# A change to a kernel

A Trainium2 kernel in raw Bass. Each change is traced through the code before it is run; then its result is given, and at the end why.

## The inputs

From the reference program:

~~~python
kernel_name = 'mk_gps_d2_gnn_r16_015d8a'
~~~

The reference program's inputs, by name, type and shape:

~~~text
x: float32 [6250, 256]
src: int32 [100000]
dst: int32 [100000]
edge_weight: float32 [100000]
L0_gnn_W1: float32 [256, 512]
L0_gnn_b1: float32 [512]
L0_gnn_W2: float32 [512, 256]
L0_gnn_b2: float32 [256]
L0_mix_Wq: float32 [256, 256]
L0_mix_Wk: float32 [256, 256]
L0_mix_Wv: float32 [256, 256]
L0_mix_Wm: float32 [256, 256]
L0_mix_W1: float32 [512, 512]
L0_mix_W2: float32 [512, 256]
L0_mix_g1: float32 [256]
L0_mix_b1: float32 [256]
L0_mix_g2: float32 [256]
L0_mix_b2: float32 [256]
L0_ffn_router_w: float32 [32, 256]
L0_ffn_router_b: float32 [32]
L0_ffn_W1: float32 [32, 256, 64]
L0_ffn_b1: float32 [32, 64]
L0_ffn_W2: float32 [32, 64, 256]
L0_ffn_b2: float32 [32, 256]
L1_gnn_weight: float32 [256, 256]
L1_mix_Wq: float32 [4, 256, 256]
L1_mix_Wk: float32 [4, 256, 256]
L1_mix_Wv: float32 [4, 256, 256]
L1_mix_Wo: float32 [4, 256, 256]
L1_mix_bo: float32 [4, 256]
L1_mix_ln1_g: float32 [4, 256]
L1_mix_ln1_b: float32 [4, 256]
L1_mix_W1: float32 [4, 256, 1024]
L1_mix_b1: float32 [4, 1024]
L1_mix_W2: float32 [4, 1024, 256]
L1_mix_b2: float32 [4, 256]
L1_mix_ln2_g: float32 [4, 256]
L1_mix_ln2_b: float32 [4, 256]
L1_ffn_router_w1: float32 [256, 128]
L1_ffn_router_b1: float32 [128]
L1_ffn_router_w2: float32 [128, 6]
L1_ffn_router_b2: float32 [6]
L1_ffn_expert_w1: float32 [6, 256, 256]
L1_ffn_expert_b1: float32 [6, 256]
L1_ffn_expert_w2: float32 [6, 256, 256]
L1_ffn_expert_b2: float32 [6, 256]
L1_ffn_expert_w3: float32 [6, 256, 256]
L1_ffn_expert_b3: float32 [6, 256]
~~~

## The kernel

This version passes the check below. Parts that the changes do not touch are left out, as marked.

~~~python
from contextlib import ExitStack
import concourse.bass as bass
from concourse import mybir
from concourse.alu_op_type import AluOpType as ALU
F32 = mybir.dt.float32
BF16 = mybir.dt.bfloat16
I32 = mybir.dt.int32
U32 = mybir.dt.uint32
ACT = mybir.ActivationFunctionType
AX = mybir.AxisListType
N, D, E = 6250, 256, 100000
T = 125
NT = N // T
CH = 2 * T
NC = N // CH
NP = (NC + 1) // 2
P = 128
EM = E // P
EC = EM + 1
# ... lines 20 to 23 left out
NS = 2 * NG
HEADS, DH = 8, 32
LAYERS = 4
NEXP, HEXP = 32, 64
NEXP1 = 6
EPS = 1e-5
ATT_EPS = 1e-6
SCALE = DH ** -0.25
LOWEST = -3.0e38
ROUND = 12582912.0
GUESS = 0x5F3759DF
# ... lines 35 to 39 left out
RSQRT = ["var", "bits", "half", "guess"] + [f"newton{n}{x}" for n in range(3) for x in "abc"]
# ... lines 41 to 59 left out
BESIDE = 3
# ... lines 61 to 63 left out
def named(now, *names):
    return [(x, now) for x in names]
C0_PE = (named(0, "h0") + named(1, "hT") + named(0, "h1") + named(1, "a0") + named(0, "o0", "h2") + named(1, "a1")
         + named(0, "o1", "h3") + named(1, "g") + named(0, "o2", "h4", "o3", "h5") + named(1, "zT")
         + named(0, "o4", "h6") + named(1, "logit") + named(0, "o5", "h7") + named(1, "oneT") + named(0, "o6", "out"))
C0_ACT = (named(0, "h0") + named(1, "hT") + named(0, "h1") + named(1, "a0") + named(0, "h2") + named(1, "a1")
# ... lines 70 to 80 stand in the diff
NX = (2 * N + NEXP1 * (TILE - 1)) // TILE
X_PE = named(2, "turn") + named(1, "a") + named(0, "b") + named(-1, "c")
X_ACT = named(2, "turn") + named(1, "a") + named(0, "b")
# ... lines 84 to 89 stand in the diff
        for j in range(-2, total + 1):
            for name, later in names:
                if 0 <= j + later < total:
                    self.count[name, j + later] = len(self.count) + 1
    def done(self, name, j):
        return self.sem, self.count[name, j]
    def add(self, name, j):
        self.made += 1
        assert self.count[name, j] == self.made, (name, j)
        return self.sem, 1
    def end(self):
        return self.sem, len(self.count)
# ... lines 102 to 118 left out
        self.sem, self.base, self.names, self.ahead = sem, {}, {}, {}
        self.phase, self.next, self.begun = None, 0, 0
        at = 0
# ... lines 122 to 128 left out
    def done(self, phase, stage, i, s=1):
        names, early = self.names[phase], self.ahead[phase]
        if stage in early:
            if first(i):
                return self.sem, self.base[phase] + 2 * early.index(stage) + s + 1
            i = i - 1
        at = self.base[phase] + 2 * len(early) + 2 * names.index(stage) + s + 1
        return self.sem, i * (2 * len(names)) + at
    def add(self, phase, stage, slots, s=None):
        names, early = self.names[phase], self.ahead[phase]
        n = 2 if s is None else 3 - len(slots)
        if self.phase != phase:
            self.phase, self.next, self.begun = phase, 0, 0
        if self.begun < 2 * len(early):
            assert early[self.begun // 2] == stage, stage
            self.begun += n
            return self.sem, n
        skipped = 0
        if stage not in early and len(slots) == 1:
            while names[self.next // 2] in early:
                self.next += 2
                skipped += 2
        assert names[self.next // 2] == stage and (self.next % 2 if s else not self.next % 2), stage
        self.next += n
        if stage not in early and len(slots) == 1 and set(names[self.next // 2:]) <= set(early):
            skipped += 2 * len(names) - self.next
            self.next = 2 * len(names)
        self.next %= 2 * len(names)
        return self.sem, n + skipped
# ... lines 158 to 162 left out
    def done(self, phase, i, s):
        before = self.phases.index(phase) * (NP - s)
        return self.sems[s], 16 * i + 16 * (before + 1)
# ... lines 166 to 180 left out
def pairs_late(engine, body, then=None):
# ... lines 182 to 200 left out
def build(nc, a, out):
    ctx = ExitStack()
    with ctx:
        def sb(name, shape, dt=F32):
            return ctx.enter_context(nc.sbuf_tensor("sb_" + name, shape, dt))
        def sem(name):
            return ctx.enter_context(nc.semaphore(name))
        def dram(name, shape, dt=F32):
            return nc.dram_tensor("scratch_" + name, shape, dt).ap()
        xn0_d, r_d, x2_d, xn1_d, q0_d = (dram(n, [N, D]) for n in ("xn0", "r", "x2", "xn1", "q0"))
        zs_d = dram("zs", [NEXP1 * CAP, D])
# ... lines 212 to 214 left out
        def tiles(x):
            return x.rearrange("(t p) n -> p t n", p=T)
        state_all = sb("STATE", [128, NT * (D + 1)])
        free_all = sb("FREE", [128, NT * (D + 1)])
        SUM = [x[0:T, :].rearrange("p (t n) -> p t n", n=D + 1) for x in (state_all, free_all)]
        XM = SUM[0][:, :, 0:D]
        work = {n: sb("work_" + n, [128, 2, 512]) for n in ("XC", "ZT", "QT", "KT", "TM", "FT", "QF")}
        VT = sb("VT", [T, 2, 2, 2, 129])
        HT = sb("HT", [128, 2, 8, CH])
        W0 = sb("W0", [128, 2048])
        W1 = sb("W1", [128, 4096])
        rows = sb("rows", [128, RING, D + 1])
        onehot = work["TM"][:, :, :].rearrange("p s n -> p (s n)")[:, 0:RING * T].rearrange("p (u n) -> p u n", n=T)
        srec = sb("srec", [128, NS, 2])
# ... lines 229 to 234 stand in the diff
        blocks = sb("blocks", [128, 128])
        iota_t = sb("iota_t", [128, T])
        iota_b = sb("iota_b", [P, NT])
        iota32 = sb("iota32", [T, NEXP])
# ... lines 239 to 243 left out
        rowR, rowS = sb("rowR", [T, NEXP]), sb("rowS", [T, NEXP1])
        STAT, MV = sb("STAT", [T, 2, 2, 6]), sb("MV", [T, 2, 2, 2])
        RV, RY, RT = (sb(n, [T, 2, 2]) for n in ("RV", "RY", "RT"))
        DN = sb("DN", [T, 2, 16])
        KM = sb("KM", [128, 2, 2])
        NM, NEG, AL, RUN = (sb(n, [128, 2]) for n in ("NM", "NEG", "AL", "RUN"))
        LG, OH = sb("LG", [T, 2, 2, NEXP]), sb("OH", [T, 2, 2, NEXP])
        MX, IXF = sb("MX", [T, 2, 2, 8]), sb("IXF", [T, 2, 2, 8])
        IX = sb("IX", [T, 2, 2, 8], U32)
        LM, GD, GA, GB = (sb(n, [T, 2, 2]) for n in ("LM", "GD", "GA", "GB"))
        DG, DY, DT = (sb(n, [T, NT]) for n in ("DG", "DY", "DT"))
# ... lines 255 to 261 left out
        col_at, at = {}, 0
        for name, source in vectors.items():
# ... lines 264 to 270 left out
        def col(name, n):
            return cols[:, col_at[name] + n:col_at[name] + n + 1]
        def tok(b, s):
            return b[0:T, s, :].rearrange("p (t n) -> p t n", t=2)
        def feat(b, s):
            return b[:, s, 0:2 * CH].rearrange("p (k n) -> p k n", k=2)
        XC, ZT, QT, KT, TM = ([tok(work[n], s) for s in range(2)] for n in ("XC", "ZT", "QT", "KT", "TM"))
        ZB = [tok(work["TM"], s) for s in range(2)]
        FT, QF, PF = ([feat(work[n], s) for s in range(2)] for n in ("FT", "QF", "XC"))
# ... lines 280 to 285 left out
        bank = [ctx.enter_context(nc.psum_tensor(f"bank{n}", [128, 512], F32)) for n in range(8)]
        PA, PB, PC = ([bank[3 * s + n] for s in range(2)] for n in range(3))
        PSUMS = bank[6:8]
        def ptok(b):
            return b[0:T, :].rearrange("p (t n) -> p t n", t=2)
        def pfeat(b):
            return b[:, 0:2 * CH].rearrange("p (k n) -> p k n", k=2)
# ... lines 293 to 298 left out
        w1_gnn = part(W0, 0, 2, D)
# ... lines 300 to 313 left out
        bexp1 = W1[0:NEXP1, 512 * NEXP1:512 * NEXP1 + D]
        w1_rh, w1_router = part(W0, 512, 2, 128), part(W0, 768, 1, NEXP1)
        spare, taken = srec[:, :, :].rearrange("p t c -> p (t c)"), [0]
        def carve(n, of=128):
# ... lines 318 to 331 stand in the diff
        ended, began, chosen = (carve(NX, NEXP1) for _ in range(3))
        exp_row, real, tile_in = (carve(NX, 1) for _ in range(3))
        exp_of, in_of = (carve(NX, 1).bitcast(I32) for _ in range(2))
        BIAS = carve(4 * XRING).rearrange("p (q m u b) -> p q m u b", q=XRING, m=2, u=1)
# ... lines 336 to 341 left out
        GY = [HT[0:T, :, :, :].rearrange("p s b n -> p (s b n)")[:, 4 * D * q:4 * D * (q + 1)]
# ... lines 343 to 346 left out
        pos = [xs(3).bitcast(U32), free_all[:, 8192:8192 + EC].bitcast(U32)]
        rec = [xs(4, 2), free_all[:, 8192 + EC:8192 + 3 * EC]]
        assert 7 * EC <= 8192
        keyf, blk, is_b, scan, rank, start, lane, tmp = (state_all[:, n * EC:(n + 1) * EC] for n in range(8))
# ... lines 351 to 358 left out
        def transfers(name, phases):
            return Transfers([sem(f"{name}_{s}") for s in range(2)], phases)
# ... lines 361 to 366 left out
        f_stored = transfers("f_stored", ["A0"])
        k_stored = transfers("k_stored", ["B0"])
# ... lines 369 to 375 stand in the diff
        xn1_read, x2_read, z_scattered = ([sem(f"{n}_{s}") for s in range(2)] for n in
                                          ("xn1_read", "x2_read", "z_scattered"))
        tile_loaded, y_stored = ([sem(f"{n}_{q}") for q in range(XRING)] for n in ("tile_loaded", "y_stored"))
        y_gathered = [sem(f"y_gathered_{q}") for q in range(YRING)]
# ... lines 380 to 383 left out
        ROUTE_STEPS = ["tiles", "whole", "began", "ended", "done", "begun", "chosen", "row", "real", "in", "rel", "in0",
                       "last", "exp_of", "in_of"]
        def route(step):
            return route_step, ROUTE_STEPS.index(step) + 1
        xn0_loaded, r_loaded, x2_stored, xn1_stored = ([sem(f"{n}_{s}") for s in range(2)] for n in
# ... lines 389 to 391 left out
        weights_loaded = {p: sem("weights_" + p.replace(".", "_")) for p in PHASES}
# ... lines 393 to 405 left out
        scattered = [[sem(f"scattered_{e}_{h}") for h in range(FLYING)] for e in range(2)]
        def all_scattered(e):
# ... lines 408 to 413 stand in the diff
        group_added = sem("group_added")
        agg_zeroed = sem("agg_zeroed")
        sums_zeroed = sem("sums_zeroed")
        degree_step = sem("degree_step")
        def wait(engine, mark):
            engine.wait_ge(*mark)
        def hold(engine):
            engine.nop(nofuse=True)
# ... lines 422 to 463 left out
        CHUNKS = ((slice(0, FIRST_COLUMNS), slice(FIRST_COLUMNS, EC)), (slice(0, EC),))
# ... lines 465 to 470 left out
        def _(sp):
# ... lines 472 to 587 left out
            for n in range(LAYERS):
# ... lines 589 to 605 left out
                def load_b1(i, slots, phase=f"B1.{n}"):
                    for s in slots:
                        if not first(i):
                            wait(sp, pe_done.done(phase, "att", i - 1, s))
                        sp.dma_start(QF[s], qT_d[bass.ds(2 * i + s, 1), :, :]
                                     .rearrange("u p (k n) -> p (u k) n", k=2)).then_inc(q_loaded.sems[s], 16)
                pairs_late(sp, load_b1, load_for_next)
# ... lines 613 to 636 stand in the diff
            def by_tile(x):
                return x.rearrange("(t p u) n -> p t (u n)", p=128, u=2)
            def load_tile(t):
                at = sp.value_load(in_of[0:1, t:t + 1], min_val=0, max_val=NEXP1 * CAP_TILES - 1)
                sp.dma_start(XB[t % XRING].rearrange("p u n -> p (u n)").rearrange("p (t n) -> p t n", t=1),
                             by_tile(zs_d)[:, bass.ds(at, 1), :]).then_inc(tile_loaded[t % XRING], 16)
# ... lines 643 to 660 left out
        def _(pool):
            def made(ins):
                ins.then_inc(consts_made, 1)
# ... lines 664 to 707 left out
            def gather(e, table, t):
                pool.wait_ge(row_free, e * NS + t + 1)
                nc.gpsimd.indirect_dma_start(
                    out=rows[:, t % RING, 0:D], out_offset=None, in_=table,
                    in_offset=bass.IndirectOffsetOnAxis(
                        ap=row_of[:, t:t + 1].bitcast(U32), axis=0)).then_inc(gathered[t % RING], 16)
# ... lines 714 to 727 left out
            ahead_of = NS // BESIDE
            for t in range(NS):
                gather(0, xn0_d, t)
                if t % BESIDE == BESIDE - 1:
# ... lines 732 to 737 stand in the diff
            pool.wait_ge(row_free, RING + NS)
# ... lines 739 to 743 left out
            pool.wait_ge(srec_taken, 8)
# ... lines 745 to 758 stand in the diff
                for e in range(NEXP1):
                    nc.gpsimd.indirect_dma_start(
                        out=zs_d, out_offset=bass.IndirectOffsetOnAxis(ap=pad_rows[:, h, e:e + 1], axis=0),
                        in_=zero_rows, in_offset=None).then_inc(pads_scattered, 16)
# ... lines 763 to 766 left out
            for j in range(NC):
                if j >= YRING:
                    pool.wait_ge(gate_added, 4 * (j - YRING + 1))
                    hold(pool)
                for t in range(2):
# ... lines 772 to 778 stand in the diff
            def move(dst, source, func=ACT.Copy, **k):
                return nc.scalar.activation(dst, source, func, **k)
            act.wait_ge(consts_turned, 1)
            move(cols[:], PC[0][:, 0:n_cols]).then_inc(consts_turned, 1)
            move(w0_router[:], PC[0][:, 128:128 + 2 * NEXP].rearrange("p (k e) -> p k e", k=2)).then_inc(consts_turned, 1)
            act.wait_ge(consts_turned, 3)
            act.wait_ge(consts_made, 19)
            def body_a0(i, slots):
                for s in slots:
                    wait(act, pe_done.done("A0", "zT", i, s))
                    if not first(i):
                        wait(act, f_stored.done("A0", i - 1, s))
                    move(FT[s], pfeat(PA[s])).then_inc(*act_done.add("A0", "zT", slots, s))
# ... lines 792 to 861 left out
            for n in range(LAYERS):
# ... lines 863 to 869 left out
                def body_a1(i, slots, after, phase=f"A1.{n}", n=n, begin=begin_a1):
# ... lines 871 to 889 left out
                    for s in slots:
# ... lines 891 to 893 left out
                        move(QF[s], pfeat(PB[s])).then_inc(*act_done.add(phase, "qT", slots, s))
# ... lines 895 to 898 left out
                def body_b1(i, slots, phase=f"B1.{n}", n=n):
                    for s in slots:
                        wait(act, pe_done.done(phase, "zT", i, s))
                        for k in range(2):
                            ins = move(FT[s][:, k, :], pfeat(PB[s])[:, k, :], ACT.Identity,
                                       bias=col("ln2_b", 2 * n + k), scale=col("ln2_g", 2 * n + k))
                        ins.then_inc(*act_done.add(phase, "zT", slots, s))
                    for p in range(4):
                        for s in slots:
                            wait(act, pe_done.done(phase, f"h{p}", i, s))
                            for b in range(2):
                                ins = move(HT[:, s, 2 * p + b, :], pfeat((PB, PC)[p % 2][s])[:, b, :], ACT.Gelu,
                                           bias=col("up_b", 8 * n + 2 * p + b))
                            ins.then_inc(*act_done.add(phase, f"h{p}", slots, s))
# ... lines 913 to 935 stand in the diff
            def relu_tile(t, stage, into, source, m):
                wait(act, x_pe.done(stage, t))
                for b in range(2):
                    ins = move(into[t % 2][:, b, :], whole(source[t % 2])[:, b, :], ACT.Relu,
                               bias=BIAS[:, t % XRING, m, 0, b:b + 1])
                ins.then_inc(*x_act.add(stage, t))
            for b in range(-2, NX + 1):
                if b + 2 < NX:
                    wait(act, x_pe.done("turn", b + 2))
                    move(XT[b % 2], whole(PA[b % 2])).then_inc(*x_act.add("turn", b + 2))
                if 0 <= b + 1 < NX:
                    wait(act, x_dve.done("bias", b + 1))
# ... lines 948 to 951 left out
        def _(dve):
            def self_wait(phase, stage, i, s=1):
                wait(dve, dve_done.done(phase, stage, i, s))
            def rsqrt(v, y, t, half_bits, mark):
                mark(1, nc.vector.tensor_scalar(y.bitcast(I32), v.bitcast(I32), 1, None, ALU.arith_shift_right))
                mark(2, nc.vector.tensor_scalar(v, v, -0.5, None, ALU.mult))
                mark(3, nc.vector.tensor_scalar(y.bitcast(I32), y.bitcast(I32), -1, half_bits, ALU.mult, ALU.add))
                for n in range(3):
                    mark(4 + 3 * n, nc.vector.tensor_tensor(t, y, y, ALU.mult))
                    mark(5 + 3 * n, nc.vector.tensor_tensor(t, t, v, ALU.mult))
                    mark(6 + 3 * n, nc.vector.scalar_tensor_tensor(y, t, 1.5, y, ALU.add, ALU.mult))
# ... lines 963 to 987 left out
            def normed(s, dst, x, t):
                return nc.vector.tensor_scalar(dst[:, t, :], x[:, t, :], MV[:, s, t, 0:1], RY[:, s, t:t + 1],
                                               ALU.subtract, ALU.mult)
# ... lines 991 to 1414 left out
                    nc.vector.tensor_copy(IXF[:, s, :, :], IX[:, s, :, :]).then_inc(*c0_dve.add("argf", c))
# ... lines 1416 to 1551 left out
            clear(nc.vector.memset(P8, -1.0))
            clear(nc.vector.tensor_scalar(CAPS, iota32[:, 0:8], float(CAP), None, ALU.mult))
            for h in range(2):
                clear(nc.vector.tensor_scalar(pad_from[:, h, :], iota_b[:, 0:NEXP1], float(CAP), 128.0 * h,
# ... lines 1556 to 1646 stand in the diff
                ins.then_inc(route_step, 1)
                counts[0] += 1
# ... lines 1649 to 1654 left out
            step("tiles", nc.vector.tensor_scalar(tilesT, COUNTST, 1.0 / TILE, (TILE - 1) / (2.0 * TILE),
                                                  ALU.mult, ALU.add))
            step("whole", nc.vector.tensor_scalar(tilesT, tilesT, ROUND, ROUND, ALU.add, ALU.subtract))
            nc.vector.tensor_tensor(pad_at, pad_from, COUNTS.rearrange("p (u e) -> p u e", u=1)
                                    .to_broadcast([128, 2, NEXP1]), ALU.add).then_inc(pads_ready, 1)
# ... lines 1660 to 1664 left out
            step("done", nc.vector.tensor_scalar(ended, iota_t[0:NEXP1, 0:NX], endedT[0:NEXP1, :], None, ALU.is_ge))
# ... lines 1666 to 1676 left out
            def place_results():
# ... lines 1678 to 1687 left out
                place(nc.vector.tensor_copy(Y_AT, POSF))
            place_results()
            biases = cols[:, col_at["exp1_b1"]:col_at["exp1_b1"] + 4 * NEXP1]\
                .rearrange("p (m e b) -> p m e b", m=2, e=NEXP1)
# ... lines 1692 to 1697 stand in the diff
                    wait(dve, x_pe.done("ab"[m], t - 2))
                nc.vector.tensor_copy(WX[m][t % 2].rearrange("p k (u n) -> p u k n", u=1),
                                      w1_exp[m][:, bass.ds(of_tile[t], 1), :, :]).then_inc(*x_dve.add(f"w{m}", t))
            for b in range(-2, NX + 1):
                t = b + 2
                if t < NX:
# ... lines 1704 to 1707 left out
                    nc.vector.tensor_copy(BIAS[:, t % XRING], biases[:, :, bass.ds(e, 1), :])\
                        .then_inc(*x_dve.add("bias", t))
# ... lines 1710 to 1718 left out
            for j in range(NC):
                dve.wait_ge(y_gathered[j % YRING], 64 * (j // YRING + 1))
                for k in range(2):
                    for t in range(2):
# ... lines 1723 to 1729 stand in the diff
            def turn_tok(dst, source, n=2):
                for k in range(n):
                    for t in range(2):
                        ins = nc.tensor.transpose(dst[:, k, T * t:T * t + T], source[:, t, 128 * k:128 * k + 128],
                                                  ident[0:T, 0:T])
                return ins
            def tokens(dst, source, w, k0=0, k1=2, begin=True, end=True):
                for k in range(k0, k1):
                    for t in range(2):
                        ins = nc.tensor.matmul(dst[:, t, :], source[:, k, T * t:T * t + T], w[:, k, :],
                                               start=(begin and k == k0 and t == 0), stop=(end and k == k1 - 1),
                                               skip_group_check=True)
                return ins
# ... lines 1743 to 2088 left out
                pairs_next(pe, begin_b1, body_b1)
            enter_c1(pe)
# ... lines 2091 to 2139 stand in the diff
            nc.tensor.matmul(PSUMS[0][0:8, 16:17], ACC, ones[0:T, 0:1], start=True, stop=True).then_inc(route_sums, 1)
            wait(pe, route("whole"))
            nc.tensor.matmul(PSUMS[1][0:8, 0:1], lower[0:8, 0:8], tilesT, start=True, stop=True).then_inc(route_sums, 1)
# ... lines 2143 to 2223 left out
~~~

## The check

Each version is built for the chip and then run in the instruction-level simulator with its race detector on. The run must end, and the outputs must be finite and agree with the reference within bounds. A version can fail by a data race, a semaphore race, a deadlock, NaN or inf, wrong values, a read of memory that it has not written, or a refusal by the build. The simulator fills memory that was never written with NaN and refuses most reads of bytes that still belong to an earlier tile.

## Change 1, to the kernel above

~~~diff
--- before.py
+++ after.py
@@ -70,11 +70,11 @@
           + named(0, "h3", "h4", "h5") + named(1, "zT") + named(0, "h6", "h7"))
 C0_DVE = (named(1, "h") + named(-1, "x2", "nstats", "nmean", *["n" + x for x in RSQRT], "xn")
           + named(1, "x1", "stats", "mean", *RSQRT, "z", "logit", "max", "arg", "argf", "one", "oneT", "mask"))
-C1_PE = named(1, "hT", "gnn") + named(0, "rank") + named(1, "zT", "rh", "logit")
-C1_ACT = named(1, "hT") + named(0, "pexp", "gexp") + named(1, "zT", "rh")
-C1_DVE = (named(1, "xa") + named(0, "logit", "lmax", "lsub") + named(1, "x3", "stats", "mean")
-          + named(0, "lsum", "lrec", "p", "max", "arg", "argf", "one", "pair", "gdif") + named(1, *RSQRT, "z")
-          + named(0, "gsum", "g1", "g2", "at", "prod", "pos", "index", "acc0", "acc1"))
+C1_PE = named(0, "rank") + named(1, "zT", "rh", "logit") + named(2, "hT", "gnn")
+C1_ACT = named(0, "pexp", "gexp") + named(1, "zT", "rh") + named(2, "hT")
+C1_DVE = (named(1, "x3", "stats", "mean") + named(2, "h") + named(0, "logit", "lmax", "lsub") + named(1, *RSQRT)
+          + named(0, "lsum", "lrec", "p", "max", "arg", "argf", "one", "pair", "gdif") + named(1, "z")
+          + named(0, "gsum", "g1", "g2", "at", "prod", "pos", "index", "add", "acc") + named(2, "xa"))
 TILE = 256
 CAP = TILE * ((N + 2 * TILE - 1) // TILE)
 CAP_TILES = CAP // TILE
@@ -84,6 +84,8 @@
 X_DVE = named(2, "w0", "bias") + named(1, "w1") + named(-1, "y")
 XRING = 4
 YRING = 3
+def slots_of(j):
+    return 0 if j >= NP else 2 if 4 * j + 2 < NT else 1
 class Steps:
     def __init__(self, sem, names, total=NC):
         self.sem, self.count, self.made = sem, {}, 0
@@ -229,6 +231,7 @@
         row_of = sb("row_of", [128, NS])
         gblk = sb("gblk", [1, 2, NG], I32)
         order = sb("order", [1, NT], I32)
+        rest = sb("rest", [128, 320])
         ident = sb("ident", [128, 128])
         ones = sb("ones", [128, 128])
         lower = sb("lower", [128, 128])
@@ -318,14 +321,17 @@
             taken[0] += n
             assert taken[0] <= 2 * NS
             return spare[0:of, taken[0] - n:taken[0]]
-        POS = carve(4 * NC, T).bitcast(U32).rearrange("p (j t k) -> p j t k", j=NC, t=2)
-        GATE = carve(4 * NC, T).rearrange("p (j t k) -> p j t k", j=NC, t=2)
-        ONE, PROD = (carve(64, T).rearrange("p (s t k e) -> p s t k e", s=2, t=2, k=2) for _ in range(2))
-        PAIR, AT, P8 = (carve(32, T).rearrange("p (s t e) -> p s t e", s=2, t=2) for _ in range(3))
-        POSF, OWN, SHIFTS = (carve(4 * NC, T).rearrange("p (j t k) -> p j t k", j=NC, t=2) for _ in range(3))
-        Y_AT = carve(4 * NC, T).bitcast(U32).rearrange("p (j t k) -> p j t k", j=NC, t=2)
+        POS, Y_AT = (carve(2 * NT, T).bitcast(U32).rearrange("p (t k) -> p t k", k=2) for _ in range(2))
+        GATE, POSF, OWN, SHIFTS = (carve(2 * NT, T).rearrange("p (t k) -> p t k", k=2) for _ in range(4))
         shift = carve(NEXP1, T)
-        ACC, CAPS = carve(8, T), carve(8, T)
+        ONE, PROD = (carve(64, T).rearrange("p (t k e) -> p t k e", t=4, k=2) for _ in range(2))
+        PAIR, AT, P8 = (carve(32, T).rearrange("p (t e) -> p t e", t=4) for _ in range(3))
+        ACC, CAPS, ADD = (carve(8, T) for _ in range(3))
+        ZR = [QT, [tok(W0[:, 1024:2048].rearrange("p (s n) -> p s n", s=2), s) for s in range(2)]]
+        def four(x):
+            return x[:, :, :].rearrange("p s t -> p (s t)")
+        LG4, MX4, IX4, STAT4, MV4 = (x[:, :, :, :].rearrange("p s t e -> p (s t) e") for x in (LG, MX, IX, STAT, MV))
+        LM4, GD4, GA4, RV4, RY4, RT4 = (four(x) for x in (LM, GD, GA, RV, RY, RT))
         pad_from, pad_at = (carve(2 * NEXP1).rearrange("p (h e) -> p h e", h=2) for _ in range(2))
         pad_rows = carve(2 * NEXP1).bitcast(U32).rearrange("p (h e) -> p h e", h=2)
         tilesT, beganT, endedT = (carve(1, 8) for _ in range(3))
@@ -369,7 +375,7 @@
         ALL_TRANSFERS = [x_loaded, z_loaded, q_loaded, f_loaded, q_stored, z_stored, f_stored, k_stored]
         c0_pe, c0_act, c0_dve = (Steps(sem(f"c0_{n}"), names)
                                  for n, names in (("pe", C0_PE), ("act", C0_ACT), ("dve", C0_DVE)))
-        c1_pe, c1_act, c1_dve = (Steps(sem(f"c1_{n}"), names)
+        c1_pe, c1_act, c1_dve = (Steps(sem(f"c1_{n}"), names, NP)
                                  for n, names in (("pe", C1_PE), ("act", C1_ACT), ("dve", C1_DVE)))
         x_pe, x_act, x_dve = (Steps(sem(f"expert_{n}"), names, NX)
                               for n, names in (("pe", X_PE), ("act", X_ACT), ("dve", X_DVE)))
@@ -408,6 +414,7 @@
             return [(scattered[e][h], 16 * ((EC - h + FLYING - 1) // FLYING)) for h in range(FLYING)]
         srec_loaded = [sem(f"srec_loaded_{e}") for e in range(2)]
         srec_taken = sem("srec_taken")
+        rested = sem("rested")
         gathered = [sem(f"gathered_{q}") for q in range(RING)]
         row_free = sem("row_free")
         onehot_made = sem("onehot_made")
@@ -613,24 +620,30 @@
             enter_c1(sp)
             def expert(m, e):
                 return w1_exp[m][:, e, :, :], byk(a[f"L1_ffn_expert_w{m + 1}"][e])
-            def load_c1(j):
-                sp.dma_start(ZT[j % 2], tiles(xn1_d)[:, 2 * j:2 * j + 2, :]).then_inc(xn1_read[j % 2], 16)
-                sp.dma_start(XC[j % 2], tiles(x2_d)[:, 2 * j:2 * j + 2, :]).then_inc(x2_read[j % 2], 16)
-            for j in range(2):
-                load_c1(j)
+            def load_xn1(j, s):
+                n = 4 * j + 2 * s
+                sp.dma_start(ZT[s], tiles(xn1_d)[:, n:n + 2, :]).then_inc(xn1_read[s], 16)
+            def load_x2(j, s):
+                n = 4 * j + 2 * s
+                sp.dma_start(XC[s], tiles(x2_d)[:, n:n + 2, :]).then_inc(x2_read[s], 16)
+            for s in range(2):
+                load_xn1(0, s)
+                load_x2(0, s)
             load("exp_up", (bexp1, a["L1_ffn_expert_b3"]), *[expert(0, e) for e in range(NEXP1)])
             sp.wait_ge(routing_cleared, 7)
-            for j in range(NC):
-                wait(sp, c1_pe.done("hT", j))
-                if j + 2 < NC:
-                    wait(sp, c1_dve.done("xa", j))
-                    load_c1(j + 2)
-                if j < 2 * NEXP1:
-                    dst, source = expert(1 + j // NEXP1, j % NEXP1)
+            for j in range(NP):
+                wait(sp, c1_dve.done("h", j))
+                for s in range(slots_of(j + 1)):
+                    load_xn1(j + 1, s)
+                for n in range(2 * j, min(2 * j + 2, 2 * NEXP1)):
+                    dst, source = expert(1 + n // NEXP1, n % NEXP1)
                     sp.dma_start(dst, source).then_inc(weights_loaded["exp_rest"], 16)
+                wait(sp, c1_dve.done("xa", j))
+                for s in range(slots_of(j + 1)):
+                    load_x2(j + 1, s)
             weight_loads["exp_rest"] = 16 * 2 * NEXP1
             for s in range(2):
-                sp.wait_ge(z_scattered[s], 64 * ((NC + 1 - s) // 2))
+                sp.wait_ge(z_scattered[s], 64 * sum(slots_of(j) for j in range(s, NP, 2)))
             sp.wait_ge(pads_scattered, 16 * 2 * NEXP1)
             wait(sp, c1_dve.end())
             wait(sp, c1_pe.end())
@@ -732,6 +745,9 @@
                     scatter(1, t // BESIDE)
             for c in range(ahead_of, EC):
                 scatter(1, c)
+                if c > ahead_of:
+                    pool.wait_ge(rested, c - ahead_of)
+                nc.gpsimd.memset(rest[:], 0.0).then_inc(rested, 1)
             for mark in all_scattered(1):
                 wait(pool, mark)
             pool.wait_ge(group_added, NG + 2)
@@ -745,14 +761,14 @@
             hold(pool)
             for t in range(NS):
                 gather(1, xn1_d, t)
-            for j in range(NC):
+            for j in range(NP):
                 wait(pool, c1_dve.done("index", j))
                 hold(pool)
-                for t in range(2):
+                for n in range(2 * slots_of(j)):
                     for k in range(2):
                         nc.gpsimd.indirect_dma_start(
-                            out=zs_d, out_offset=bass.IndirectOffsetOnAxis(ap=POS[:, j, t, k:k + 1], axis=0),
-                            in_=QT[j % 2][:, t, :], in_offset=None).then_inc(z_scattered[j % 2], 16)
+                            out=zs_d, out_offset=bass.IndirectOffsetOnAxis(ap=POS[:, 4 * j + n, k:k + 1], axis=0),
+                            in_=ZR[j % 2][n // 2][:, n % 2, :], in_offset=None).then_inc(z_scattered[j % 2], 16)
             pool.wait_ge(pads_ready, 2)
             hold(pool)
             for h in range(2):
@@ -772,7 +788,7 @@
                     for k in range(2):
                         nc.gpsimd.indirect_dma_start(
                             out=GY[j % YRING][:, t, k, :], out_offset=None, in_=ys_d,
-                            in_offset=bass.IndirectOffsetOnAxis(ap=Y_AT[:, j, t, k:k + 1], axis=0))\
+                            in_offset=bass.IndirectOffsetOnAxis(ap=Y_AT[:, 2 * j + t, k:k + 1], axis=0))\
                             .then_inc(y_gathered[j % YRING], 16)
         @block.scalar
         def _(act):
@@ -913,23 +929,27 @@
                 pairs(act, body_b1)
             enter_c1(act)
             def body_c1(j):
-                c = j + 1
-                if c < NC:
-                    wait(act, c1_pe.done("hT", c))
-                    move(FT[c % 2], pfeat(PA[c % 2])).then_inc(*c1_act.add("hT", c))
                 if 0 <= j:
-                    s = j % 2
+                    n = 2 * slots_of(j)
                     wait(act, c1_dve.done("lsub", j))
-                    move(LG[:, s, :, 0:NEXP1], LG[:, s, :, 0:NEXP1], ACT.Exp).then_inc(*c1_act.add("pexp", j))
+                    move(LG4[:, 0:n, 0:NEXP1], LG4[:, 0:n, 0:NEXP1], ACT.Exp).then_inc(*c1_act.add("pexp", j))
                     wait(act, c1_dve.done("gdif", j))
-                    move(GD[:, s, :], GD[:, s, :], ACT.Exp).then_inc(*c1_act.add("gexp", j))
-                if c < NC:
-                    wait(act, c1_pe.done("zT", c))
-                    move(QF[c % 2], pfeat(PA[c % 2])).then_inc(*c1_act.add("zT", c))
-                    wait(act, c1_pe.done("rh", c))
-                    move(HT[:, c % 2, 0, :], PC[c % 2][:, 0:CH], ACT.Relu, bias=col("rh_b", 0))\
-                        .then_inc(*c1_act.add("rh", c))
-            for j in range(-1, NC):
+                    move(GD4[:, 0:n], GD4[:, 0:n], ACT.Exp).then_inc(*c1_act.add("gexp", j))
+                if 0 <= j + 1 < NP:
+                    wait(act, c1_pe.done("zT", j + 1))
+                    for s in range(slots_of(j + 1)):
+                        ins = move(QF[s], pfeat(PA[s]))
+                    ins.then_inc(*c1_act.add("zT", j + 1))
+                    wait(act, c1_pe.done("rh", j + 1))
+                    for s in range(slots_of(j + 1)):
+                        ins = move(HT[:, s, 0, :], PC[s][:, 0:CH], ACT.Relu, bias=col("rh_b", 0))
+                    ins.then_inc(*c1_act.add("rh", j + 1))
+                if j + 2 < NP:
+                    wait(act, c1_pe.done("hT", j + 2))
+                    for s in range(slots_of(j + 2)):
+                        ins = move(FT[s], pfeat(PA[s]))
+                    ins.then_inc(*c1_act.add("hT", j + 2))
+            for j in range(-2, NP):
                 body_c1(j)
             def whole(b):
                 return b[:, :].rearrange("p (k n) -> p k n", k=2)
@@ -1556,91 +1576,98 @@
                                               ALU.mult, ALU.add))
             clear(nc.vector.tensor_tensor(pad_from, pad_from, iota_p[:].rearrange("p (u n) -> p u n", u=1)
                                           .to_broadcast([128, 2, NEXP1]), ALU.add))
-            def three(x, n):
-                return x.rearrange("p t (k u) -> p t k u", u=1).to_broadcast([T, 2, 2, n])
-            def wide(x, s, n):
-                return x[:, s, :].rearrange("p (t u) -> p t u", u=1).to_broadcast([T, 2, n])
+            def wide(x, n):
+                return x.rearrange("p (t u) -> p t u", u=1).to_broadcast([T, x.shape[1], n])
             def body_c1(j):
-                c = j + 1
                 def made(stage, ins, n=j):
                     ins.then_inc(*c1_dve.add(stage, n))
                     wait(dve, c1_dve.done(stage, n))
-                s, r = j % 2, c % 2
-                lg = LG[:, s, :, 0:NEXP1]
-                if c < NC:
-                    wait(dve, (x2_read[r], 16 * (c // 2 + 1)))
-                    nc.vector.tensor_tensor(KT[r], XC[r], XM[:, 2 * c:2 * c + 2, :], ALU.add)\
-                        .then_inc(*c1_dve.add("xa", c))
+                n, r = 2 * slots_of(j), 2 * slots_of(j + 1)
+                at, ch = 4 * j, 4 * (j + 1)
+                lg = LG4[:, 0:n, 0:NEXP1]
+                if 0 <= j + 1 < NP:
+                    wait(dve, c1_dve.done("xa", j + 1))
+                    wait(dve, c1_pe.done("gnn", j + 1))
+                    for t in range(r):
+                        ins = nc.vector.scalar_tensor_tensor(XM[:, ch + t, :], ptok(PB[t // 2])[:, t % 2, :],
+                                                             DY[:, ch + t:ch + t + 1], TM[t // 2][:, t % 2, :],
+                                                             ALU.mult, ALU.add)
+                    made("x3", ins, j + 1)
+                    hold(dve)
+                    for t in range(r):
+                        ins = nc.vector.bn_stats(STAT4[:, t, :], XM[:, ch + t, :])
+                    made("stats", ins, j + 1)
+                    hold(dve)
+                    for t in range(r):
+                        ins = nc.vector.bn_aggr(MV4[:, t, :], STAT4[:, t, :])
+                    made("mean", ins, j + 1)
+                if j + 2 < NP:
+                    for s in range(slots_of(j + 2)):
+                        wait(dve, (xn1_read[s], 16 * (j + 3)))
+                        ins = nc.vector.tensor_tensor(KT[s], ZT[s], SUM[1][:, 4 * (j + 2) + 2 * s:4 * (j + 2) + 2 * s + 2, 0:D],
+                                                      ALU.add)
+                    ins.then_inc(*c1_dve.add("h", j + 2))
                 if j >= 0:
                     wait(dve, c1_pe.done("logit", j))
                     made("logit", nc.vector.tensor_tensor(
-                        lg, PC[s][0:T, 256:272].rearrange("p (t e) -> p t e", t=2)[:, :, 0:NEXP1],
-                        rowS[:].rearrange("p (u e) -> p u e", u=1).to_broadcast([T, 2, NEXP1]), ALU.add))
-                    made("lmax", nc.vector.tensor_reduce(LM[:, s, :], lg, AX.X, ALU.max))
-                    made("lsub", nc.vector.tensor_tensor(lg, lg, wide(LM, s, NEXP1), ALU.subtract))
-                if c < NC:
-                    wait(dve, c1_dve.done("xa", c))
-                    wait(dve, c1_pe.done("gnn", c))
-                    for t in range(2):
-                        ins = nc.vector.scalar_tensor_tensor(XM[:, 2 * c + t, :], ptok(PB[r])[:, t, :],
-                                                             DY[:, 2 * c + t:2 * c + t + 1], KT[r][:, t, :],
-                                                             ALU.mult, ALU.add)
-                    made("x3", ins, c)
-                    hold(dve)
-                    for t in range(2):
-                        ins = nc.vector.bn_stats(STAT[:, r, t, :], XM[:, 2 * c + t, :])
-                    made("stats", ins, c)
-                    hold(dve)
-                    for t in range(2):
-                        ins = nc.vector.bn_aggr(MV[:, r, t, :], STAT[:, r, t, :])
-                    made("mean", ins, c)
+                        lg, PSUMS[0][0:T, 0:8 * n].rearrange("p (t e) -> p t e", t=n)[:, :, 0:NEXP1],
+                        rowS[:].rearrange("p (u e) -> p u e", u=1).to_broadcast([T, n, NEXP1]), ALU.add))
+                    made("lmax", nc.vector.tensor_reduce(LM4[:, 0:n], lg, AX.X, ALU.max))
+                    made("lsub", nc.vector.tensor_tensor(lg, lg, wide(LM4[:, 0:n], NEXP1), ALU.subtract))
+                if 0 <= j + 1 < NP:
+                    def norm_mark(k, ins):
+                        made(RSQRT[k], ins, j + 1)
+                    norm_mark(0, nc.vector.tensor_scalar(RV4[:, 0:r], MV4[:, 0:r, 1], EPS, None, ALU.add))
+                    rsqrt(RV4[:, 0:r], RY4[:, 0:r], RT4[:, 0:r], GUESS, norm_mark)
                 if j >= 0:
                     wait(dve, c1_act.done("pexp", j))
-                    made("lsum", nc.vector.tensor_reduce(LM[:, s, :], lg, AX.X, ALU.add))
-                    made("lrec", nc.vector.reciprocal(LM[:, s, :], LM[:, s, :]))
-                    made("p", nc.vector.tensor_tensor(P8[:, s, :, 0:NEXP1], lg, wide(LM, s, NEXP1), ALU.mult))
+                    made("lsum", nc.vector.tensor_reduce(LM4[:, 0:n], lg, AX.X, ALU.add))
+                    made("lrec", nc.vector.reciprocal(LM4[:, 0:n], LM4[:, 0:n]))
+                    made("p", nc.vector.tensor_tensor(P8[:, 0:n, 0:NEXP1], lg, wide(LM4[:, 0:n], NEXP1), ALU.mult))
                     hold(dve)
-                    for t in range(2):
-                        ins = nc.vector.max(MX[:, s, t, :], P8[:, s, t, :])
+                    for t in range(n):
+                        ins = nc.vector.max(MX4[:, t, :], P8[:, t, :])
                     made("max", ins)
                     hold(dve)
-                    for t in range(2):
-                        ins = nc.vector.max_index(IX[:, s, t, :], MX[:, s, t, :], P8[:, s, t, :])
+                    for t in range(n):
+                        ins = nc.vector.max_index(IX4[:, t, :], MX4[:, t, :], P8[:, t, :])
                     made("arg", ins)
-                    made("argf", nc.vector.tensor_copy(OWN[:, j], IX[:, s, :, 0:2]))
+                    made("argf", nc.vector.tensor_copy(OWN[:, at:at + n], IX4[:, 0:n, 0:2]))
                     made("one", nc.vector.tensor_tensor(
-                        ONE[:, s], iota32[:, 0:8].rearrange("p (a b n) -> p a b n", a=1, b=1).to_broadcast([T, 2, 2, 8]),
-                        three(OWN[:, j], 8), ALU.is_equal))
-                    made("pair", nc.vector.tensor_tensor(PAIR[:, s], ONE[:, s, :, 0, :], ONE[:, s, :, 1, :], ALU.add))
-                    made("gdif", nc.vector.tensor_tensor(GD[:, s, :], MX[:, s, :, 1], MX[:, s, :, 0], ALU.subtract))
-                if c < NC:
-                    def norm_mark(k, ins):
-                        made(RSQRT[k], ins, c)
-                    norm_mark(0, nc.vector.tensor_scalar(RV[:, r, :], MV[:, r, :, 1], EPS, None, ALU.add))
-                    rsqrt(RV[:, r, :], RY[:, r, :], RT[:, r, :], GUESS, norm_mark)
-                    if c >= 2:
-                        wait(dve, c1_pe.done("zT", c - 2))
-                        wait(dve, (z_scattered[r], 64 * (c // 2)))
-                    for t in range(2):
-                        ins = normed(r, QT[r], XM[:, 2 * c:2 * c + 2, :], t)
-                    ins.then_inc(*c1_dve.add("z", c))
+                        ONE[:, 0:n], iota32[:, 0:8].rearrange("p (a b n) -> p a b n", a=1, b=1).to_broadcast([T, n, 2, 8]),
+                        OWN[:, at:at + n].rearrange("p t (k u) -> p t k u", u=1).to_broadcast([T, n, 2, 8]), ALU.is_equal))
+                    made("pair", nc.vector.tensor_tensor(PAIR[:, 0:n], ONE[:, 0:n, 0, :], ONE[:, 0:n, 1, :], ALU.add))
+                    made("gdif", nc.vector.tensor_tensor(GD4[:, 0:n], MX4[:, 0:n, 1], MX4[:, 0:n, 0], ALU.subtract))
+                if 0 <= j + 1 < NP:
+                    if j >= 1:
+                        wait(dve, (z_scattered[(j + 1) % 2], 64 * sum(slots_of(i) for i in range((j + 1) % 2, j, 2))))
+                    for t in range(r):
+                        ins = nc.vector.tensor_scalar(ZR[(j + 1) % 2][t // 2][:, t % 2, :], XM[:, ch + t, :],
+                                                      MV4[:, t, 0:1], RY4[:, t:t + 1], ALU.subtract, ALU.mult)
+                    ins.then_inc(*c1_dve.add("z", j + 1))
                 if j >= 0:
                     wait(dve, c1_act.done("gexp", j))
-                    made("gsum", nc.vector.tensor_scalar(GA[:, s, :], GD[:, s, :], 1.0, None, ALU.add))
-                    made("g1", nc.vector.reciprocal(GATE[:, j, :, 0], GA[:, s, :]))
-                    made("g2", nc.vector.tensor_tensor(GATE[:, j, :, 1], GD[:, s, :], GATE[:, j, :, 0], ALU.mult))
+                    made("gsum", nc.vector.tensor_scalar(GA4[:, 0:n], GD4[:, 0:n], 1.0, None, ALU.add))
+                    made("g1", nc.vector.reciprocal(GATE[:, at:at + n, 0], GA4[:, 0:n]))
+                    made("g2", nc.vector.tensor_tensor(GATE[:, at:at + n, 1], GD4[:, 0:n], GATE[:, at:at + n, 0], ALU.mult))
                     wait(dve, c1_pe.done("rank", j))
                     made("at", nc.vector.tensor_tensor(
-                        AT[:, s], PSUMS[s][0:T, 0:16].rearrange("p (t e) -> p t e", t=2),
-                        CAPS.rearrange("p (u e) -> p u e", u=1).to_broadcast([T, 2, 8]), ALU.add))
+                        AT[:, 0:n], PSUMS[1][0:T, 0:8 * n].rearrange("p (t e) -> p t e", t=n),
+                        CAPS.rearrange("p (u e) -> p u e", u=1).to_broadcast([T, n, 8]), ALU.add))
                     made("prod", nc.vector.tensor_tensor(
-                        PROD[:, s], ONE[:, s],
-                        AT[:, s].rearrange("p t (u e) -> p t u e", u=1).to_broadcast([T, 2, 2, 8]), ALU.mult))
-                    made("pos", nc.vector.tensor_reduce(POSF[:, j], PROD[:, s], AX.X, ALU.add))
-                    made("index", nc.vector.tensor_copy(POS[:, j], POSF[:, j]))
-                    for t in range(2):
-                        made(f"acc{t}", nc.vector.tensor_tensor(ACC, ACC, PAIR[:, s, t, :], ALU.add))
-            for j in range(-1, NC):
+                        PROD[:, 0:n], ONE[:, 0:n],
+                        AT[:, 0:n].rearrange("p t (u e) -> p t u e", u=1).to_broadcast([T, n, 2, 8]), ALU.mult))
+                    made("pos", nc.vector.tensor_reduce(POSF[:, at:at + n], PROD[:, 0:n], AX.X, ALU.add))
+                    made("index", nc.vector.tensor_copy(POS[:, at:at + n], POSF[:, at:at + n]))
+                    made("add", nc.vector.tensor_reduce(ADD, PAIR[:, 0:n].rearrange("p t e -> p e t"), AX.X, ALU.add))
+                    made("acc", nc.vector.tensor_tensor(ACC, ACC, ADD, ALU.add))
+                if j + 2 < NP:
+                    for s in range(slots_of(j + 2)):
+                        wait(dve, (x2_read[s], 16 * (j + 3)))
+                        ins = nc.vector.tensor_tensor(TM[s], XC[s], XM[:, 4 * (j + 2) + 2 * s:4 * (j + 2) + 2 * s + 2, :],
+                                                      ALU.add)
+                    ins.then_inc(*c1_dve.add("xa", j + 2))
+            for j in range(-2, NP):
                 body_c1(j)
             counts = [0]
             def step(name, ins):
@@ -1692,6 +1719,8 @@
             wait(dve, c1_pe.end())
             for name in ("exp_up", "exp_rest"):
                 dve.wait_ge(weights_loaded[name], weight_loads[name])
+            for s in range(2):
+                dve.wait_ge(z_scattered[s], 64 * sum(slots_of(j) for j in range(s, NP, 2)))
             of_tile = {}
             def take_weights(t, m):
                 if t >= 2:
@@ -1723,7 +1752,7 @@
                         if k:
                             dve.wait_ge(gate_added, 4 * j + 1 + t)
                         x = XM[:, 2 * j + t, :]
-                        nc.vector.scalar_tensor_tensor(x, GY[j % YRING][:, t, k, :], GATE[:, j, t, k:k + 1], x,
+                        nc.vector.scalar_tensor_tensor(x, GY[j % YRING][:, t, k, :], GATE[:, 2 * j + t, k:k + 1], x,
                                                        ALU.mult, ALU.add).then_inc(gate_added, 1)
         @block.tensor
         def _(pe):
@@ -2091,49 +2120,44 @@
             pe.wait_ge(weights_loaded["gnn1"], weight_loads["gnn1"])
             pe.wait_ge(routing_cleared, 2)
             def body_c1(j):
-                c = j + 1
-                s, r = j % 2, c % 2
-                if c < NC:
-                    pe.wait_ge(xn1_read[r], 16 * (c // 2 + 1))
-                    if c >= 2:
-                        wait(pe, c1_act.done("zT", c - 2))
-                    for k in range(2):
+                if j >= 0:
+                    n = 2 * slots_of(j)
+                    wait(pe, c1_dve.done("pair", j))
+                    rank = PSUMS[1][0:T, 0:8 * n].rearrange("p (t e) -> p t e", t=n)
+                    nc.tensor.matmul(rank, lower[0:T, 0:T], PAIR[:, 0:n], start=True, stop=False, skip_group_check=True)
+                    for t in range(n - 1):
+                        nc.tensor.matmul(rank[:, t + 1:n], ones[0:T, 0:T], PAIR[:, t:t + 1, :].to_broadcast([T, n - 1 - t, 8]),
+                                         start=False, stop=False, skip_group_check=True)
+                    nc.tensor.matmul(rank, ones[0:T, 0:T], ACC.rearrange("p (u e) -> p u e", u=1).to_broadcast([T, n, 8]),
+                                     start=False, stop=True, skip_group_check=True).then_inc(*c1_pe.add("rank", j))
+                if 0 <= j + 1 < NP:
+                    wait(pe, c1_dve.done("z", j + 1))
+                    for s in range(slots_of(j + 1)):
+                        ins = turn_tok(pfeat(PA[s]), ZR[(j + 1) % 2][s])
+                    ins.then_inc(*c1_pe.add("zT", j + 1))
+                    wait(pe, c1_act.done("zT", j + 1))
+                    for s in range(slots_of(j + 1)):
+                        for k in range(2):
+                            ins = nc.tensor.matmul(PC[s][:, 0:CH], w1_rh[:, k, :], QF[s][:, k, :],
+                                                   start=(k == 0), stop=(k == 1))
+                    ins.then_inc(*c1_pe.add("rh", j + 1))
+                    wait(pe, c1_act.done("rh", j + 1))
+                    for s in range(slots_of(j + 1)):
                         for t in range(2):
-                            dst = pfeat(PA[r])[:, k, T * t:T * t + T]
-                            nc.tensor.matmul(dst, ZT[r][:, t, 128 * k:128 * k + 128], ident[0:T, 0:T],
-                                             start=(k == 0 and t == 0), stop=False, skip_group_check=True)
-                            ins = nc.tensor.matmul(dst, SUM[1][:, 2 * c + t, 128 * k:128 * k + 128], ident[0:T, 0:T],
-                                                   start=False, stop=True, skip_group_check=True)
-                    ins.then_inc(*c1_pe.add("hT", c))
-                    wait(pe, c1_act.done("hT", c))
-                    if c >= 2:
-                        wait(pe, c1_dve.done("x3", c - 2))
-                    tokens(ptok(PB[r]), FT[r], w1_gnn).then_inc(*c1_pe.add("gnn", c))
-                if j >= 0:
-                    wait(pe, c1_dve.done("pair", j))
-                    rank = PSUMS[s][0:T, 0:16].rearrange("p (t e) -> p t e", t=2)
-                    nc.tensor.matmul(rank, lower[0:T, 0:T], PAIR[:, s], start=True, stop=False, skip_group_check=True)
-                    for t in range(2):
-                        nc.tensor.matmul(rank[:, t, :], ones[0:T, 0:T], ACC, start=False, stop=(t == 0),
-                                         skip_group_check=True)
-                    nc.tensor.matmul(rank[:, 1, :], ones[0:T, 0:T], PAIR[:, s, 0, :], start=False, stop=True,
-                                     skip_group_check=True).then_inc(*c1_pe.add("rank", j))
-                if c < NC:
-                    wait(pe, c1_dve.done("z", c))
-                    turn_tok(pfeat(PA[r]), QT[r]).then_inc(*c1_pe.add("zT", c))
-                    wait(pe, c1_act.done("zT", c))
-                    if c >= 2:
-                        wait(pe, c1_dve.done("logit", c - 2))
-                    for k in range(2):
-                        ins = nc.tensor.matmul(PC[r][:, 0:CH], w1_rh[:, k, :], QF[r][:, k, :],
-                                               start=(k == 0), stop=(k == 1))
-                    ins.then_inc(*c1_pe.add("rh", c))
-                    wait(pe, c1_act.done("rh", c))
-                    for t in range(2):
-                        ins = nc.tensor.matmul(PC[r][0:T, 256 + 8 * t:256 + 8 * t + NEXP1],
-                                               HT[:, r, 0, T * t:T * t + T], w1_router[:, 0, :], start=True, stop=True)
-                    ins.then_inc(*c1_pe.add("logit", c))
-            for j in range(-1, NC):
+                            at = 8 * (2 * s + t)
+                            ins = nc.tensor.matmul(PSUMS[0][0:T, at:at + NEXP1], HT[:, s, 0, T * t:T * t + T],
+                                                   w1_router[:, 0, :], start=True, stop=True)
+                    ins.then_inc(*c1_pe.add("logit", j + 1))
+                if j + 2 < NP:
+                    wait(pe, c1_dve.done("h", j + 2))
+                    for s in range(slots_of(j + 2)):
+                        ins = turn_tok(pfeat(PA[s]), KT[s])
+                    ins.then_inc(*c1_pe.add("hT", j + 2))
+                    wait(pe, c1_act.done("hT", j + 2))
+                    for s in range(slots_of(j + 2)):
+                        ins = tokens(ptok(PB[s]), FT[s], w1_gnn)
+                    ins.then_inc(*c1_pe.add("gnn", j + 2))
+            for j in range(-2, NP):
                 body_c1(j)
             wait(pe, c1_dve.end())
             nc.tensor.matmul(PSUMS[0][:, 0:8], ones[0:T, :], ACC, start=True, stop=True)
~~~

### Trace

1. The diff in order.
- `C1_PE`, `C1_ACT`, `C1_DVE`: new stage order, with offsets 0, 1 and 2.
- `slots_of`.
- `rest`, [128,320] fp32; semaphore `rested`.
- `POS`, `Y_AT`, `GATE`, `POSF`, `OWN`, `SHIFTS` become [T,50,2]. `ONE`, `PROD`, `PAIR`, `AT`, `P8` get four tiles. `ADD` is new. `ZR` is `QT` plus `W0[:, 1024:2048]`. Four-tile views are added.
- C1 steps run over NP.
- SP: loads gated on `h` and `xa`; two expert pieces per trip.
- Pool: a paced memset and four-tile scatters; `Y_AT` indexed by tile.
- ACT, DVE and PE bodies work on up to four tiles. Logits move to `PSUMS[0]`, ranks to `PSUMS[1]`, and `xa` from `KT` to `TM`.
- DVE waits on `z_scattered` before `take_weights`; `GATE` indexed by tile.

2. Trip counts. NT=50, NC=25, NP=13. `slots_of(0..11)`=2 (at j=11, 46<50), `slots_of(12)`=1 (50<50 is false), `slots_of(13)`=0. Tiles: 12*4+2=50. At j=12, n=2 and `at`=48, so `OWN[:, 48:50]` ends exactly at the limit.

3. Does the emission order meet the assertion in `Steps.add`? PE emits rank(j); zT, rh, logit(j+1); hT, gnn(j+2). ACT emits pexp, gexp(j); zT, rh(j+1); hT(j+2). DVE emits x3, stats, mean(j+1); h(j+2); logit, lmax, lsub(j); the 13 RSQRT marks(j+1); lsum to gdif(j); z(j+1); gsum to index, add, acc(j); xa(j+2). Each equals its list, and the bodies start at -2 as the counter does. The guards `0 <= j + 1 < NP` and `j + 2 < NP` match the count's condition.

4. First trips, for a cycle. At j=-2 DVE makes h(0) with `xn1_read` at 16 and xa(0) with `x2_read` at 16. PE makes hT(0), ACT copies it, and PE makes gnn(0). At j=-1 DVE waits gnn(0), makes x3(0) and h(1), then z(0). h(1) needs load 1, which SP issues after h(0). PE zT(0) waits z(0), and ACT zT(0), PE rh(0), ACT rh(0), PE logit(0) follow. PE hT(1) needs h(1), which precedes z(0). At j=0 logit(0) is ready; pair(0) precedes z(1), so rank(0) can run before PE waits for z(1). DVE `at` waits rank(0) only. No cycle appears.

5. Last trips. At j=11 stages for 12 use one slot and h(13) is absent. At j=12 only offset-0 stages run. SP waits h(12) and xa(12), both made at j=10. The chain ends.

6. Load semaphores. `xn1_read[s]` gains 16 per trip; h(j+2) wants `16 * (j + 3)`, the total of loads 0..j+2. Load j+3 is issued only after h(j+2), so no later DMA can fill the count. `x2_read` follows the same pattern through xa. For j=12 only slot 0 loads and only slot 0 is waited on. `ZT` is overwritten after h(j), whose increment sits on the last slot's add, and `XC` after xa(j).

7. `KT` and `TM`. Can h(j+3) overwrite `KT` under PE's transpose? In that DVE trip x3(j+2) first waits gnn(j+2), which PE completes after hT(j+2). `TM` is written by xa(j+2) and read by x3(j+2) next trip behind `wait(dve, c1_dve.done("xa", j + 1))`. `TM` also holds `onehot`, and DVE writes it at j=-2. The edge pass must be complete for the sums read by h(0), but the waits in `enter_c1` are left out.

8. h now reads `SUM[1]` on DVE, where PE read it before. DVE's DRAIN does not make such a read safe by itself, as the Trainium skill (VectorE page) says. The clears just before it include a read-modify-write of `pad_from`, which suggests self-waits in `clear`, whose body is left out.

9. Expert weights into freed memory. Formerly piece n followed hT(n), after tiles 0..2n+1 were read. Now pieces 2j and 2j+1 follow h(j), after tiles 0..4j+3. The larger piece 2j+1 needs tiles through 4j+3, the same set. At j=5 pieces 10 and 11 go out, 12 in all, matching `16 * 2 * NEXP1`.

10. `ZR`. z(j+1) writes parity (j+1)%2, last read by zT(j-1) and by scatter j-1. The old explicit zT wait is gone, but DVE has just waited logit(j), which PE finishes after zT(j-1). For j=3 the scatter wait covers range(0,3,2), so 64*4=256; scatters 0 and 2 give 2*(8 DMAs*16)=256. Finals are 832 and 768. Scatter j reads `ZR[j % 2]` after index(j), which follows z(j).

11. `W0[:, 1024:2048]`. The printed GNN and router parts end at column 774. z(1) is the first write there, after logit(0) on PE, so earlier PE reads are complete. Later `WX` writes come after `c1_pe.end()` and the new `z_scattered` wait. The placements of `WX` and `zero_rows` are left out.

12. PSUM. `PA[s]`: hT(j+2) follows PE's wait for ACT zT(j+1), and zT(j+2) follows ACT hT(j+2). `PB[s]`: gnn(j+2) follows h(j+2), which DVE makes after x3(j+1). `PC[s]`: ACT rh is awaited before PE continues. `PSUMS[0]`: logit(j+1) is written after z(j+1), which follows DVE's logit(j). `PSUMS[1]`: rank(j+1) waits pair(j+1), past at(j). No two engines meet in a bank.

13. Rank arithmetic, n=4. The first matmul starts all 32 columns. PAIR 0 is added to tiles 1..3, PAIR 1 to 2..3, PAIR 2 to 3, and ACC to all. Does `start=True` clear a live group? On PSUM, as the Trainium skill puts it, it clears the bank's bits, but only this group is live in bank 7. Each logit matmul is whole by itself. acc(j) waits rank(j), and rank(j+1) sees acc(j). `ADD` reduces [T,8,n] to [T,8], correct for n=2 too.

14. ACT buffers. `FT`, `QF` and `HT` are rewritten only after a later PE stage that follows their reader. `LG4` and `GD4` are single-buffered, but DVE waits pexp and gexp before its next write. `P8` columns 6 and 7 keep -1.0 from the memset.

15. Pool. The first memset has no wait; at c=`ahead_of`+1 the wait is 1 after one increment. Each fill waits for the one before, and nothing reads `rest`.

16. Space. `carve` grows from 846 to 854 columns in this group; `NG`, from which `NS` is formed, is left out, though 100000 edges need at least 782 slots, so 2*NS is at least 1564. `rest` adds 1280 bytes per partition; the full total cannot be formed. `place_results` uses the reshaped `OWN` and `POSF` in unseen lines.

17. Weighing. Every printed buffer and bank reuse closes on a wait, and counts match at both ends. The riskiest new access is the `ZR[1]` write in W0, closed by `wait(dve, c1_pe.done("logit", j))` and the parity scatter wait. What remains rests on unseen lines: entry waits, total space and `place_results`. The forecast is a pass.

Verdict before the run: it passes the check (chance of passing: 82 in 100).

### Result

The version passed the check. It also gave the right result on a Trainium2 chip.

## Why change 1 passed

A near version failed with a data race:

~~~text
RaceCondition: Single-core race (core 0)
WRITE(sb_W0) without proper synchronization with prior op READ(sb_W0) that updates z_scattered_1 to 672, but this WRITE only waited on z_scattered_1 >= 640. The prior op is SDMA packets on SWDGE queue 0 (qPoolDynamic) engines 0,1,13,14,15 (#3416 on engine 0).
Prior Instruction I-19459 :  PL DMACopy out=[dt.float32@scratch_zs_set:[[256, 39936], [1, 256]]] in=[dt.float32@sb_W0_set+1024:[[2048, 125], [1, 256]], dt.uint32@sb_srec_set+89:[[1760, 125], [1, 1]], R[Pool_last_index_19457]] queue=qPoolDynamic mode=Copy oob_is_err=True cce_op=AluOpType.bypass single_packet=False ant_dge_precooked=False  update:S[z_scattered_1]+=16
[cut]
~~~

From that version to this one:

~~~diff
--- before.py
+++ after.py
@@ -1720,4 +1720,6 @@
             for name in ("exp_up", "exp_rest"):
                 dve.wait_ge(weights_loaded[name], weight_loads[name])
+            for s in range(2):
+                dve.wait_ge(z_scattered[s], 64 * sum(slots_of(j) for j in range(s, NP, 2)))
             of_tile = {}
             def take_weights(t, m):
~~~

The weak point is the second half of `ZR`, which lies in `W0[:, 1024:2048]`. The Pool queue's scatters read it by DMA, while `c1_pe.end()` and the expert weight waits cover only PE steps and loads. Inside the loop, DVE's last wait on `z_scattered[1]` is for z(11), with j=10: parity-1 groups 1, 3, 5, 7 and 9 give 64*10 = 640. Group 11 then adds eight increments of 16, up to 768.

The near version had nothing after that 640. Its message names a read at `sb_W0_set+1024` with index column 89. That is `POS[:, 44, 1:2]`, tile 4*11, k=1, the second scatter of group 11, hence 672. The message does not name the writer; it is likely `take_weights` filling `WX`, whose placement is left out. The added `dve.wait_ge(z_scattered[s], 64 * sum(...))` asks for 832 on parity 0 and 768 on parity 1, the complete totals, before any `take_weights`. The DMA page of the Trainium skill gives the rule: only the full completion count shows that a DMA is finished. The message shows that the checker holds the later writer of W0 to it.

The trace in hindsight. The forecast was right. Steps 10 and 11 decided it: step 10 has the totals 832 and 768, and step 11 puts the `WX` writes behind the new `z_scattered` wait. Step 17 ranks the `ZR[1]` write inside the loop as riskiest; the near version broke at the later reuse of W0, which step 11 had closed. Steps 7, 8, 11 and 16 rest on left-out lines: the `enter_c1` waits, the body of `clear`, the placements of `WX` and `zero_rows`, the space total and `place_results`. The passing run settles these doubts for the simulator, and the chip result was also right. Whether the parity-0 wait is needed was not run.

To carry over. When DMA source buffers are moved into memory that a later phase rewrites, check that the later writer is ordered, by its own wait or through another engine's, behind the completion of the last scatters that read them; the loop's own reuse waits stop short of the last group.
